# A change to a kernel

A Trainium2 kernel in raw Bass. Each change is traced through the code before it is run; then its result is given, and at the end why.

## The inputs

The reference program's inputs, by name, type and shape:

~~~text
x: float32 [2, 1024, 256]
cond_1024: float32 [2, 256]
L0_cond_weight: float32 [256, 256]
L0_ffn_w_gate: float32 [704, 256]
L0_ffn_w_up: float32 [704, 256]
L0_ffn_w_down: float32 [256, 704]
L1_cond_Wk: float32 [256, 768]
L1_cond_Wr: float32 [256, 768]
L1_ffn_router_w: float32 [32, 256]
L1_ffn_router_b: float32 [32]
L1_ffn_weights1: float32 [32, 256, 64]
L1_ffn_bias1: float32 [32, 64]
L1_ffn_weights2: float32 [32, 64, 256]
L1_ffn_bias2: float32 [32, 256]
~~~

## The kernel

This version passes the check below. Parts that the changes do not touch are left out, as marked.

~~~python
from contextlib import ExitStack
import concourse.bass as bass
from concourse import mybir
ALU = mybir.AluOpType
ACT = mybir.ActivationFunctionType
AX = mybir.AxisListType
F32 = mybir.dt.float32
F16 = mybir.dt.float16
BF16 = mybir.dt.bfloat16
I32 = mybir.dt.int32
P = 128
QB = 16
W_SCALE = 32.0
H_SCALE = 16.0
GATE_SCALE = W_SCALE * H_SCALE
def build(nc, x, xt, condt, w_mod, w_gu, w_down, wk, wr, router, router_b, w1, b1, w2, b2, out):
    CH, _, KD, _ = xt.shape
    B = condt.shape[2]
    D = KD * P
    STEPS = P // B
    GU = w_gu.shape[1]
    FF = GU * 64
    KF = (FF + P - 1) // P
    FR = FF - (KF - 1) * P
    G3 = wk.shape[2]
    E = router.shape[2]
    HID = w1.shape[2]
    NB = HID // P
    GRP = 4
    WQ = GU * D + KD * FF
    with ExitStack() as ctx:
        def sb(name, shape, dt=F32):
            return ctx.enter_context(nc.sbuf_tensor(name, shape, dt))
        def bank(name):
# ... lines 35 to 41 stand in the diff
        wq_v = sb("wq_v", [P, WQ])
        wq_t = sb("wq_t", [P, WQ])
        wq_c = sb("wq_c", [P, WQ])
        wgu_t = sb("wgu_t", [P, KD, GU * P])
        wdown_t = sb("wdown_t", [P, KF, D])
        wmod = sb("wmod", [P, KD, D])
        wmod2 = sb("wmod2", [P, KD, D])
        wk_s = sb("wk_s", [P, KD, G3])
        wr_s = sb("wr_s", [P, KD, G3])
        wr_hi = sb("wr_hi", [P, KD, G3], F16)
        wr_lo = sb("wr_lo", [P, KD, G3], F16)
        router_s = sb("router_s", [P, KD, E])
        rb_s = sb("rb_s", [1, E])
        w1_s = sb("w1_s", [P, KD, HID])
        b1_s = sb("b1_s", [P, NB])
        w2_s = sb("w2_s", [P, NB, D])
        b2_s = sb("b2_s", [E, D])
        ident = sb("ident", [P, P])
        ones = sb("ones", [P, P])
        zeros = sb("zeros", [P, 512], F16)
        spread = sb("spread", [E, HID], BF16)
        spread_a = sb("spread_a", [E, HID], BF16)
        iota_m = sb("iota_m", [P, E])
        cond_s = sb("cond_s", [P, KD, B])
        ys = sb("ys", [P, KD, B])
        ys2 = sb("ys2", [P, KD, B])
        ys2_b = sb("ys2_b", [P, KD, B, STEPS])
# ... lines 69 to 73 left out
        x_s = sb("x_s", [P, D])
        xt_s = sb("xt_s", [P, KD, P])
        xm = sb("xm", [P, KD, P])
        o_s = sb("o_s", [P, D])
        oq = sb("oq", [P, D])
        oq_t = sb("oq_t", [P, KD, P])
        sig = sb("sig", [P, FF])
        gs = sb("gs", [P, FF])
        hh = sb("hh", [P, FF])
        hq = sb("hq", [P, FF])
        hq_t = sb("hq_t", [P, KF, P])
        q_amax = sb("q_amax", [P, WQ // QB])
        q_inv = sb("q_inv", [P, WQ // QB])
        q_scale = sb("q_scale", [P, WQ // QB])
        q_v = sb("q_v", [P, FF])
        q_c = sb("q_c", [P, FF])
# ... lines 90 to 95 stand in the diff
        so = sb("so", [P, KD * B])
        tc = sb("tc", [P, KD * B])
        hist = sb("hist", [P, STEPS, KD, B])
        ht = sb("ht", [P, KD, P])
        top = sb("top", [P, 1])
        cand = sb("cand", [P, E])
        first = sb("first", [P, 1])
        onehot = sb("onehot", [P, E])
        oh_t = sb("oh_t", [E, P])
        oh_tb = sb("oh_tb", [E, P], BF16)
        hid = sb("hid", [P, 2, GRP, P])
        hidm = sb("hidm", [P, 2, GRP, P])
        y_s = sb("y_s", [P, D])
        in_wq, in_mod, in_rec, in_moe = sem("in_wq"), sem("in_mod"), sem("in_rec"), sem("in_moe")
        in_x = sem("in_x")
        consts = sem("consts")
        setup_v = sem("setup_v")
# ... lines 113 to 152 stand in the diff
            pool.dma_start(wmod[:], w_mod).then_inc(in_mod, 16)
            pool.dma_start(wr_s[:], wr).then_inc(in_rec, 16)
            pool.dma_start(wk_s[:], wk).then_inc(in_rec, 16)
            pool.dma_start(router_s[:], router).then_inc(in_moe, 16)
            pool.dma_start(rb_s[:], router_b).then_inc(in_moe, 16)
            pool.dma_start(w1_s[:], w1).then_inc(in_moe, 16)
            pool.dma_start(b1_s[:], b1).then_inc(in_moe, 16)
            pool.dma_start(w2_s[:], w2).then_inc(in_moe, 16)
            pool.dma_start(b2_s[:], b2).then_inc(in_moe, 16)
            pool.memset(ones[:], 1.0).then_inc(consts, 1)
            pool.memset(spread_a[:], 1.0).then_inc(consts, 1)
            pool.iota(iota_m[:], pattern=[[1, E]], base=-E, channel_multiplier=0,
                      allow_small_or_imprecise_dtypes=True).then_inc(consts, 1)
            pool.wait_ge(consts, 3)
            pool.affine_select(out=ident[:], in_=ones[:], pattern=[[1, P]], compare_op=ALU.is_equal,
                               fill=0.0, base=0, channel_multiplier=-1).then_inc(consts, 1)
            pool.affine_select(out=spread[:], in_=spread_a[:], pattern=[[1, HID]], compare_op=ALU.is_ge,
                               fill=0.0, base=0, channel_multiplier=-(HID // E)).then_inc(consts, 1)
            pool.wait_ge(consts, 5)
            pool.affine_select(out=spread_a[:], in_=spread[:], pattern=[[-1, HID]], compare_op=ALU.is_ge,
                               fill=0.0, base=HID // E - 1, channel_multiplier=HID // E).then_inc(consts, 1)
        @block.tensor
        def _(pe):
            pe.wait_ge(consts, 6)
            pe.wait_ge(setup_v, 1)
            for b_ in (gate_g, gate_f, gate_o):
                pe.matmul(b_[:], zeros[:, :P], zeros[:], start=True, stop=True).then_inc(setup_pe, 1)
            pe.wait_ge(setup_v, 4)
            for k in range(KD):
                mm = pe.matmul(turn_b[:, :D], ys2_b[:, k].rearrange("p b t -> p (b t)"), wmod2[:, k],
                               start=(k == 0), stop=(k == KD - 1))
            mm.then_inc(setup_pe, 1)
            pe.wait_ge(setup_v, 5)
            n = 0
            for j in range(GU):
                tb = (turn_a, mm_a)[n % 2]
                if n >= 2:
                    pe.wait_ge(wq_kept, n - 1)
                for k in range(KD):
                    mm = pe.transpose(tb[:, k * P:(k + 1) * P], wq_c[:, j * D + k * P:j * D + (k + 1) * P], ident[:])
                mm.then_inc(wq_turned, 1)
                n += 1
            for f in range(KF):
                tb = (turn_a, mm_a)[n % 2]
                rows = P if f < KF - 1 else FR
                pe.wait_ge(wq_kept, n - 1)
                for k in range(KD):
                    off = GU * D + k * FF + f * P
                    mm = pe.transpose(tb[:rows, k * P:(k + 1) * P], wq_c[:, off:off + rows], ident[:])
                mm.then_inc(wq_turned, 1)
                n += 1
# ... lines 204 to 253 stand in the diff
                            mm = pe.matmul(bk[:, col + m * B:col + (m + 1) * B],
# ... lines 255 to 260 stand in the diff
                part(gate_f, 0, wr_hi, 0)
                part(gate_f, 0, wr_lo, 0)
                pe.wait_ge(lo_ready, st + 1)
                part(gate_g, 2, wr_hi, 1).then_inc(g_done, 1)
                part(gate_f, 0, wr_hi, 1).then_inc(f_done, 1)
# ... lines 266 to 313 stand in the diff
            act.activation(dsq[:], dvar[:], ACT.Sqrt).then_inc(setup_act, 1)
            n = 0
            for j in range(GU):
                tb = (turn_a, mm_a)[n % 2]
                act.wait_ge(wq_turned, n + 1)
                act.activation(wgu_t[:, :, j * P:(j + 1) * P], tb[:, :D].rearrange("p (k r) -> p k r", k=KD),
                               ACT.Copy).then_inc(wq_kept, 1)
                n += 1
            for f in range(KF):
                tb = (turn_a, mm_a)[n % 2]
                rows = P if f < KF - 1 else FR
# ... lines 325 to 351 stand in the diff
                               ACT.Tanh, scale=1.0 / GATE_SCALE)
                act.wait_ge(f_done, st + 1)
# ... lines 354 to 420 stand in the diff
            v.wait_ge(in_mod, 32)
            v.tensor_scalar(ys[:], cond_s[:], D ** -0.5, None, ALU.mult).then_inc(setup_v, 1)
            v.wait_ge(setup_v, 2)
            v.tensor_tensor(ys2[:], ys[:], ys[:], ALU.mult).then_inc(setup_v, 1)
            v.tensor_tensor(wmod2[:], wmod[:], wmod[:], ALU.mult)
            v.wait_ge(setup_v, 3)
            v.tensor_copy(ys2_b[:], ys2[:].unsqueeze(3).to_broadcast([P, KD, B, STEPS])).then_inc(setup_v, 1)
            v.tensor_copy(fold0[:, 0, 3:3 + 4 * KD * B:4], cond_s[:].rearrange("p k b -> p (k b)"))
            v.tensor_scalar(h16[:, 0, 0], cond_s[:], H_SCALE, None, ALU.mult).then_inc(hi_ready, 1)
            v.wait_ge(hi_ready, 1)
            v.scalar_tensor_tensor(h16[:, 0, 1], cond_s[:], H_SCALE, h16[:, 0, 0], ALU.mult,
                                   ALU.subtract).then_inc(lo_ready, 1)
            v.wait_ge(in_rec, 32)
            v.tensor_scalar(wr_hi[:], wr_s[:], W_SCALE, None, ALU.mult).then_inc(chain, 1)
# ... lines 435 to 441 stand in the diff
            v.reciprocal(dinv[:], dsq[:]).then_inc(chain, 1)
            v.wait_ge(chain, 18)
            v.tensor_tensor(dtmp[:], dinv[:], dinv[:], ALU.mult).then_inc(chain, 1)
            v.wait_ge(chain, 19)
            v.tensor_tensor(dtmp[:], dtmp[:], dvar[:], ALU.mult).then_inc(chain, 1)
            v.wait_ge(chain, 20)
            v.tensor_scalar(dtmp[:], dtmp[:], -0.5, 1.5, ALU.mult, ALU.add).then_inc(chain, 1)
# ... lines 449 to 494 stand in the diff
                                       ALU.mult, ALU.mult).then_inc(hi_ready, 1)
                v.scalar_tensor_tensor(hist[:, s].rearrange("p k b -> p (k b)"), so[:], H_SCALE, tc[:],
# ... lines 497 to 536 stand in the diff
    from concourse.bass_utils import run_bass_kernel_spmd
    a = {k: np.ascontiguousarray(v) for k, v in inputs.items()}
    x = a["x"]
    B, S, D = x.shape
    CH, T = S * B // P, P // B
    KD = D // P
    xc = x.reshape(B, CH, T, D).transpose(1, 0, 2, 3).reshape(CH, P, D)
    FF = a["L0_ffn_w_gate"].shape[0]
    gu = np.concatenate([a["L0_ffn_w_gate"].reshape(FF // 64, 64, D), a["L0_ffn_w_up"].reshape(FF // 64, 64, D)], axis=1)
    E, _, H = a["L1_ffn_weights1"].shape
    def halves(w):
        return w.reshape(KD, P, -1).transpose(1, 0, 2)
    laid = {
        "x": xc,
        "xt": xc.transpose(0, 2, 1).reshape(CH, KD, P, P).transpose(0, 2, 1, 3),
# ... lines 552 to 558 left out
        "router_b": a["L1_ffn_router_b"].reshape(1, E),
        "w1": halves(a["L1_ffn_weights1"].transpose(1, 0, 2).reshape(D, E * H)),
        "b1": a["L1_ffn_bias1"].reshape(E * H // P, P).T,
        "w2": a["L1_ffn_weights2"].reshape(E * H // P, P, D).transpose(1, 0, 2),
# ... lines 563 to 572 left out
~~~

## The check

Each version is built for the chip and then run in the instruction-level simulator with its race detector on. The run must end, and the outputs must be finite and agree with the reference within bounds. A version can fail by a data race, a semaphore race, a deadlock, NaN or inf, wrong values, a read of memory that it has not written, or a refusal by the build. The simulator fills memory that was never written with NaN and refuses most reads of bytes that still belong to an earlier tile.

## Change 1, to the kernel above

~~~diff
--- before.py
+++ after.py
@@ -35,7 +35,8 @@
             return ctx.enter_context(nc.psum_tensor(name, [P, 512], F32))
         def sem(name):
             return ctx.enter_context(nc.semaphore(name))
-        gate_g, gate_f, gate_o = bank("gate_g"), bank("gate_f"), bank("gate_o")
+        gates = ctx.enter_context(nc.psum_tensor("gates", [P, 3, 512], F32))
+        gate_f, gate_o, gate_g = gates[:, 0], gates[:, 1], gates[:, 2]
         turn_a, turn_b = bank("turn_a"), bank("turn_b")
         mm_a, mm_b, mm_c = bank("mm_a"), bank("mm_b"), bank("mm_c")
         wq_in = sb("wq_in", [P, WQ])
@@ -90,6 +91,8 @@
         q_t = sb("q_t", [P, FF])
         x1 = sb("x1", [P, D])
         x1_t = sb("x1_t", [P, KD, P])
+        x1_prev = sb("x1_prev", [P, D])
+        xp = sb("xp", [P, 3, STEPS * KD * B])
         h16 = sb("h16", [P, 2, 2, KD, B], F16)
         fold0 = sb("fold0", [P, 2, 4 * KD * B + 4])
         fold1 = sb("fold1", [P, 4 * KD * B + 4])
@@ -113,40 +116,50 @@
         setup_pe = sem("setup_pe")
         setup_act = sem("setup_act")
         wq_turned, wq_kept = sem("wq_turned"), sem("wq_kept")
-        chain = sem("chain")
+        chain, moe_chain = sem("chain"), sem("moe_chain")
         xm_ready, mod_done = sem("xm_ready"), sem("mod_done")
         oq_ready, oq_turned, oqt_ready = sem("oq_ready"), sem("oq_turned"), sem("oqt_ready")
         gu_done, sig_ready = sem("gu_done"), sem("sig_ready")
         hq_ready, hq_turned, hqt_ready = sem("hq_ready"), sem("hq_turned"), sem("hqt_ready")
         down_done, x1_ready, x1_turned, x1t_ready = (sem("down_done"), sem("x1_ready"),
                                                     sem("x1_turned"), sem("x1t_ready"))
-        xp_done, xp_ready = sem("xp_done"), sem("xp_ready")
+        xp_done, xp_ready, seeded = sem("xp_done"), sem("xp_ready"), sem("seeded")
         g_done, f_done, o_done = sem("g_done"), sem("f_done"), sem("o_done")
-        f_ready, tc_ready = sem("f_ready"), sem("tc_ready")
+        f_ready, o_ready, tc_ready = sem("f_ready"), sem("o_ready"), sem("tc_ready")
         c_ready, hi_ready, h_ready, lo_ready = sem("c_ready"), sem("hi_ready"), sem("h_ready"), sem("lo_ready")
         ht_ready, logits_done, top_ready = sem("ht_ready"), sem("logits_done"), sem("top_ready")
         oh_turned, oht_ready = sem("oh_turned"), sem("oht_ready")
         hid_done, hid_ready, hidm_ready = sem("hid_done"), sem("hid_ready"), sem("hidm_ready")
         y_done, y_ready, y_free = sem("y_done"), sem("y_ready"), sem("y_free")
         block = ctx.enter_context(nc.Block())
-        CHAIN = 38
+        CHAIN = 35
+        MOE_CHAIN = 3
+        SEED = 4
+        NQ = NB // GRP
         gu_tiles = [(n, min(4, GU - n)) for n in range(0, GU, 4)]
         gu_banks = (mm_a, mm_b, mm_c)
+        hid_banks = ((mm_b, mm_c), (mm_b, mm_c), (mm_a, turn_a), (mm_b, mm_c))
         @block.sync
         def _(sp):
             sp.dma_start(wq_in[:, :GU * D], w_gu.rearrange("p j d -> p (j d)")).then_inc(in_wq, 16)
             sp.dma_start(wq_in[:, GU * D:], w_down.rearrange("p j d -> p (j d)")).then_inc(in_wq, 16)
             sp.dma_start(x_s[:], x[0]).then_inc(in_x, 16)
             sp.dma_start(xt_s[:], xt[0]).then_inc(in_x, 16)
+            sp.wait_ge(x1_ready, 1)
+            sp.dma_start(x_s[:], x[1]).then_inc(in_x, 16)
+            sp.dma_start(xt_s[:], xt[1]).then_inc(in_x, 16)
             with sp.Fori(0, CH) as c:
-                sp.wait_ge(x1_ready, c + 1)
-                nxt = sp.snap((c + 1) % CH)
-                sp.dma_start(x_s[:], x[bass.ds(nxt, 1)].rearrange("a p d -> (a p) d")).then_inc(in_x, 16)
-                sp.dma_start(xt_s[:], xt[bass.ds(nxt, 1)].rearrange("a p k t -> (a p) k t")).then_inc(in_x, 16)
                 sp.wait_ge(y_ready, c + 1)
-                sp.dma_start(out[bass.ds(c, 1)].rearrange("a p d -> (a p) d"), y_s[:]).then_inc(y_free, 16)
-            sp.wait_ge(in_x, 32 * (CH + 1))
-            sp.wait_ge(y_free, 16 * (CH + 1))
+                before = sp.snap((c + (CH - 1)) % CH)
+                sp.dma_start(out[bass.ds(before, 1)].rearrange("a p d -> (a p) d"), y_s[:]).then_inc(y_free, 16)
+                sp.wait_ge(x1_ready, c + 2)
+                after = sp.snap((c + 2) % CH)
+                sp.dma_start(x_s[:], x[bass.ds(after, 1)].rearrange("a p d -> (a p) d")).then_inc(in_x, 16)
+                sp.dma_start(xt_s[:], xt[bass.ds(after, 1)].rearrange("a p k t -> (a p) k t")).then_inc(in_x, 16)
+            sp.wait_ge(y_ready, CH + 1)
+            sp.dma_start(out[CH - 1], y_s[:]).then_inc(y_free, 16)
+            sp.wait_ge(in_x, 32 * (CH + 2))
+            sp.wait_ge(y_free, 16 * (CH + 2))
         @block.gpsimd
         def _(pool):
             pool.dma_start(cond_s[:], condt).then_inc(in_mod, 16)
@@ -204,50 +217,57 @@
             pe.wait_ge(wq_kept, n)
             pe.wait_ge(in_rec, 32)
             pe.wait_ge(in_moe, 96)
-            def modulated(c):
-                pe.wait_ge(xm_ready, c + 1)
+            def modulated(n):
+                pe.wait_ge(xm_ready, n + 1)
                 for k in range(KD):
                     mm = pe.matmul(mm_a[:, :D], xm[:, k], wmod[:, k], start=(k == 0), stop=(k == KD - 1))
                 mm.then_inc(mod_done, 1)
-            def gate_up(c):
-                pe.wait_ge(oq_ready, c + 1)
+            def turn_oq(n):
+                pe.wait_ge(oq_ready, n + 1)
                 for k in range(KD):
                     mm = pe.transpose(turn_a[:, k * P:(k + 1) * P], oq[:, k * P:(k + 1) * P], ident[:])
                 mm.then_inc(oq_turned, 1)
-                pe.wait_ge(oqt_ready, c + 1)
-                for (n0, w), bk in zip(gu_tiles, gu_banks):
-                    for k in range(KD):
-                        mm = pe.matmul(bk[:, :w * P], oq_t[:, k], wgu_t[:, k, n0 * P:(n0 + w) * P],
-                                       start=(k == 0), stop=(k == KD - 1))
+            def gate_up(n, i, k):
+                if i == 0 and k == 0:
+                    pe.wait_ge(oqt_ready, n + 1)
+                (n0, w), bk = gu_tiles[i], gu_banks[i]
+                mm = pe.matmul(bk[:, :w * P], oq_t[:, k], wgu_t[:, k, n0 * P:(n0 + w) * P],
+                               start=(k == 0), stop=(k == KD - 1))
+                if k == KD - 1:
                     mm.then_inc(gu_done, 1)
-            def down(c):
-                pe.wait_ge(hq_ready, c + 1)
+            def turn_hq(n):
+                pe.wait_ge(hq_ready, n + 1)
                 for f in range(KF):
                     rows = P if f < KF - 1 else FR
-                    tb = (turn_a, turn_b)[f // 4]
+                    tb = (turn_a, mm_b)[f // 4]
                     mm = pe.transpose(tb[:rows, (f % 4) * P:(f % 4 + 1) * P], hq[:, f * P:f * P + rows], ident[:])
-                    if f == 3 or f == KF - 1:
-                        mm.then_inc(hq_turned, 1)
-                pe.wait_ge(hqt_ready, 3 * (c + 1))
-                for f in range(KF):
+                mm.then_inc(hq_turned, 1)
+            def down(n, part):
+                if part == 0:
+                    pe.wait_ge(hqt_ready, n + 1)
+                for f in range(2 * part, 2 * part + 2):
                     rows = P if f < KF - 1 else FR
                     mm = pe.matmul(mm_a[:, :D], hq_t[:rows, f], wdown_t[:rows, f], start=(f == 0), stop=(f == KF - 1))
-                mm.then_inc(down_done, 1)
-            def x_product(c):
-                pe.wait_ge(x1_ready, c + 1)
+                if part == KF // 2 - 1:
+                    mm.then_inc(down_done, 1)
+            def turn_x1(n):
+                pe.wait_ge(x1_ready, n + 1)
                 for k in range(KD):
                     mm = pe.transpose(turn_a[:, k * P:(k + 1) * P], x1[:, k * P:(k + 1) * P], ident[:])
                 mm.then_inc(x1_turned, 1)
-                pe.wait_ge(x1t_ready, c + 1)
-                for g, bk in enumerate((mm_a, mm_b, mm_c)):
-                    for m in range(KD):
-                        for k in range(KD):
-                            mm = pe.matmul(bk[:, m * P:(m + 1) * P], wk_s[:, k, g * D + m * P:g * D + (m + 1) * P],
-                                           x1_t[:, k], start=(k == 0), stop=(k == KD - 1))
+            def x_product(n, g):
+                if g == 0:
+                    pe.wait_ge(x1t_ready, n + 1)
+                bk = (mm_a[:, :D], mm_a[:, D:], mm_b[:, :D])[g]
+                for m in range(KD):
+                    for k in range(KD):
+                        mm = pe.matmul(bk[:, m * P:(m + 1) * P], wk_s[:, k, g * D + m * P:g * D + (m + 1) * P],
+                                       x1_t[:, k], start=(k == 0), stop=(k == KD - 1))
+                if g >= 1:
                     mm.then_inc(xp_done, 1)
-            def recurrent(step, s):
+            def recurrent(c, s):
                 col = s * KD * B
-                st = step + s
+                st = c * STEPS + s
                 def part(bk, g, w, piece):
                     for m in range(KD):
                         for k in range(KD):
@@ -255,6 +275,8 @@
                                            w[:, k, g * D + m * P:g * D + (m + 1) * P],
                                            h16[:, s % 2, piece, k], start=False, stop=True, skip_group_check=True)
                     return mm
+                if s % SEED == 0:
+                    pe.wait_ge(seeded, c * (STEPS // SEED) + s // SEED + 1)
                 pe.wait_ge(hi_ready, st + 1)
                 part(gate_g, 2, wr_hi, 0)
                 part(gate_g, 2, wr_lo, 0)
@@ -266,48 +288,106 @@
                 part(gate_o, 1, wr_hi, 0)
                 part(gate_o, 1, wr_lo, 0)
                 part(gate_o, 1, wr_hi, 1).then_inc(o_done, 1)
-            def route(c):
-                pe.wait_ge(ht_ready, c + 1)
+            def route(m):
+                pe.wait_ge(ht_ready, m + 1)
                 for k in range(KD):
-                    pe.matmul(mm_a[:, :E], ht[:, k], router_s[:, k], start=(k == 0), stop=False)
-                pe.matmul(mm_a[:, :E], ones[:1, :], rb_s[:], start=False, stop=True).then_inc(logits_done, 1)
-            def experts(c):
-                pe.wait_ge(top_ready, c + 1)
+                    pe.matmul(turn_a[:, :E], ht[:, k], router_s[:, k], start=(k == 0), stop=False)
+                pe.matmul(turn_a[:, :E], ones[:1, :], rb_s[:], start=False, stop=True).then_inc(logits_done, 1)
+            def turn_onehot(m):
+                pe.wait_ge(top_ready, m + 1)
                 pe.transpose(turn_a[:E, :P], onehot[:], ident[:]).then_inc(oh_turned, 1)
-                pe.wait_ge(oht_ready, c + 1)
-                pe.matmul(turn_b[:, :D], oh_t[:], b2_s[:], start=True, stop=False)
-                def second(q):
-                    pe.wait_ge(hidm_ready, c * (NB // GRP) + q + 1)
+            def out_bias(m):
+                pe.wait_ge(oht_ready, m + 1)
+                pe.matmul(turn_b[:, :D], oh_t[:], b2_s[:], start=True, stop=False, skip_group_check=True)
+            def first(m, q, part):
+                hb, mb = hid_banks[q]
+                blocks = (range(2), range(2, 3), range(3, 4))[part]
+                if part == 0:
                     for j in range(GRP):
-                        n = q * GRP + j
-                        mm = pe.matmul(turn_b[:, :D], hidm[:, q % 2, j], w2_s[:, n], start=False, stop=(n == NB - 1))
-                    return mm
-                for q in range(NB // GRP):
-                    hb, mb = (mm_b, mm_c) if q % 2 == 0 else (mm_a, turn_a)
-                    if q >= 2:
-                        pe.wait_ge(hidm_ready, c * (NB // GRP) + q - 1)
-                    for j in range(GRP):
-                        n = q * GRP + j
-                        pe.matmul(mb[:, j * P:(j + 1) * P], spread_a[:, n * P:(n + 1) * P], oh_tb[:],
-                                  start=True, stop=True)
-                        for k in range(KD):
-                            mm = pe.matmul(hb[:, j * P:(j + 1) * P], w1_s[:, k, n * P:(n + 1) * P], ht[:, k],
-                                           start=(k == 0), stop=(k == KD - 1))
+                        b0 = (q * GRP + j) * P
+                        pe.matmul(mb[:, j * P:(j + 1) * P], spread_a[:, b0:b0 + P], oh_tb[:], start=True, stop=True)
+                for j in blocks:
+                    b0 = (q * GRP + j) * P
+                    for k in range(KD):
+                        mm = pe.matmul(hb[:, j * P:(j + 1) * P], w1_s[:, k, b0:b0 + P], ht[:, k],
+                                       start=(k == 0), stop=(k == KD - 1))
+                if part == 2:
                     mm.then_inc(hid_done, 1)
-                    if q >= 1:
-                        second(q - 1)
-                second(NB // GRP - 1).then_inc(y_done, 1)
+            def second(m, q, part):
+                if part == 0:
+                    pe.wait_ge(hidm_ready, m * NQ + q + 1)
+                for j in range(2 * part, 2 * part + 2):
+                    b0 = q * GRP + j
+                    mm = pe.matmul(turn_b[:, :D], hidm[:, q % 2, j], w2_s[:, b0], start=False, stop=(b0 == NB - 1),
+                                   skip_group_check=True)
+                if q == NQ - 1 and part == 1:
+                    mm.then_inc(y_done, 1)
+            def background(c, s):
+                n = c + 1
+                if s == 2:
+                    route(c)
+                elif s == 3:
+                    modulated(n)
+                elif s == 6:
+                    turn_onehot(c)
+                elif s == 8:
+                    out_bias(c)
+                elif s in (9, 10, 11):
+                    first(c, 0, s - 9)
+                elif s == 14:
+                    turn_oq(n)
+                elif 16 <= s < 22:
+                    gate_up(n, (s - 16) // 2, s % 2)
+                elif s in (22, 23):
+                    second(c, 0, s - 22)
+                elif s in (25, 26, 27):
+                    first(c, 1, s - 25)
+                elif s in (28, 29, 30):
+                    first(c, 2, s - 28)
+                elif s in (31, 32):
+                    second(c, 1, s - 31)
+                elif s in (33, 34, 35):
+                    first(c, 3, s - 33)
+                elif s in (36, 37):
+                    second(c, 2, s - 36)
+                elif s in (41, 42):
+                    second(c, 3, s - 41)
+                elif s == 43:
+                    turn_hq(n)
+                elif s in (46, 47, 48):
+                    down(n, s - 46)
+                elif s == 50:
+                    turn_x1(n)
+                elif s in (53, 54, 55):
+                    x_product(n, s - 53)
+            modulated(0)
+            turn_oq(0)
+            for i in range(len(gu_tiles)):
+                for k in range(KD):
+                    gate_up(0, i, k)
+            turn_hq(0)
+            for part in range(KF // 2):
+                down(0, part)
+            turn_x1(0)
+            for g in range(3):
+                x_product(0, g)
             with pe.Fori(0, CH) as c:
-                modulated(c)
-                gate_up(c)
-                down(c)
-                x_product(c)
-                pe.wait_ge(xp_ready, 3 * (c + 1))
-                step = c * STEPS
                 for s in range(STEPS):
-                    recurrent(step, s)
-                route(c)
-                experts(c)
+                    recurrent(c, s)
+                    background(c, s)
+            route(CH)
+            turn_onehot(CH)
+            out_bias(CH)
+            for q in range(NQ):
+                if q >= 2:
+                    pe.wait_ge(hidm_ready, CH * NQ + q - 1)
+                for part in range(3):
+                    first(CH, q, part)
+                if q >= 1:
+                    second(CH, q - 1, 0)
+                    second(CH, q - 1, 1)
+            second(CH, NQ - 1, 0)
+            second(CH, NQ - 1, 1)
         @block.scalar
         def _(act):
             act.wait_ge(setup_v, 5)
@@ -325,27 +405,34 @@
                 act.wait_ge(wq_turned, n + 1)
                 act.activation(wdown_t[:rows, f], tb[:rows, :D], ACT.Copy).then_inc(wq_kept, 1)
                 n += 1
-            def keep_oq(c):
-                act.wait_ge(oq_turned, c + 1)
+            def keep_oq(n):
+                act.wait_ge(oq_turned, n + 1)
                 act.activation(oq_t[:].rearrange("p k t -> p (k t)"), turn_a[:, :D], ACT.Copy).then_inc(oqt_ready, 1)
-            def sigmoids(c):
-                for i, ((n0, w), bk) in enumerate(zip(gu_tiles, gu_banks)):
-                    act.wait_ge(gu_done, 3 * c + i + 1)
-                    act.activation(sig[:, n0 * 64:(n0 + w) * 64].rearrange("p (j r) -> p j r", r=64),
-                                   bk[:, :w * P].rearrange("p (j r) -> p j r", r=P)[:, :, :64],
-                                   ACT.Sigmoid).then_inc(sig_ready, 1)
-            def keep_hq(c):
-                act.wait_ge(hq_turned, 2 * c + 1)
-                act.activation(hq_t[:, :4].rearrange("p f t -> p (f t)"), turn_a[:], ACT.Copy).then_inc(hqt_ready, 1)
-                act.wait_ge(hq_turned, 2 * c + 2)
-                act.activation(hq_t[:, 4], turn_b[:, :P], ACT.Copy).then_inc(hqt_ready, 1)
-                act.activation(hq_t[:FR, 5], turn_b[:FR, P:2 * P], ACT.Copy).then_inc(hqt_ready, 1)
-            def keep_x1(c):
-                act.wait_ge(x1_turned, c + 1)
+            def sigmoid(n, i):
+                (n0, w), bk = gu_tiles[i], gu_banks[i]
+                act.wait_ge(gu_done, 3 * n + i + 1)
+                act.activation(sig[:, n0 * 64:(n0 + w) * 64].rearrange("p (j r) -> p j r", r=64),
+                               bk[:, :w * P].rearrange("p (j r) -> p j r", r=P)[:, :, :64],
+                               ACT.Sigmoid).then_inc(sig_ready, 1)
+            def keep_hq(n, part):
+                if part == 0:
+                    act.wait_ge(hq_turned, n + 1)
+                    act.activation(hq_t[:, :4].rearrange("p f t -> p (f t)"), turn_a[:], ACT.Copy)
+                else:
+                    act.activation(hq_t[:, 4], mm_b[:, :P], ACT.Copy)
+                    act.activation(hq_t[:FR, 5], mm_b[:FR, P:2 * P], ACT.Copy).then_inc(hqt_ready, 1)
+            def keep_x1(n):
+                act.wait_ge(x1_turned, n + 1)
                 act.activation(x1_t[:].rearrange("p k t -> p (k t)"), turn_a[:, :D], ACT.Copy).then_inc(x1t_ready, 1)
-            def gates(step, s):
+            def keep_xp(n, g):
+                act.wait_ge(xp_done, 2 * n + max(g, 1))
+                src = (mm_a[:, :D], mm_a[:, D:], mm_b[:, :D])[g]
+                act.activation(xp[:, g].rearrange("p (t m b) -> p m b t", t=STEPS, m=KD),
+                               src.rearrange("p (m b t) -> p m b t", m=KD, b=B), ACT.Copy,
+                               scale=GATE_SCALE).then_inc(xp_ready, 1)
+            def gate_functions(c, s):
                 col, w = s * KD * B, KD * B
-                st = step + s
+                st = c * STEPS + s
                 act.wait_ge(g_done, st + 1)
                 act.activation(fold0[:, s % 2, 4:4 + 4 * w].rearrange("p (a b) -> p a b", b=4)[:, :, 0:2],
                                gate_g[:, col:col + w].unsqueeze(2).to_broadcast([P, w, 2]),
@@ -354,67 +441,102 @@
                 act.activation(fold1[:, 4:4 + 4 * w:4], gate_f[:, col:col + w], ACT.Sigmoid,
                                scale=1.0 / GATE_SCALE).then_inc(f_ready, 1)
                 act.wait_ge(o_done, st + 1)
-                act.activation(so[:], gate_o[:, col:col + w], ACT.Sigmoid, scale=1.0 / GATE_SCALE)
+                act.activation(so[:], gate_o[:, col:col + w], ACT.Sigmoid, scale=1.0 / GATE_SCALE).then_inc(o_ready, 1)
                 act.wait_ge(c_ready, st + 1)
                 act.activation(tc[:], fold0[:, (s + 1) % 2, 3:3 + 4 * w:4], ACT.Tanh).then_inc(tc_ready, 1)
-            def route(c):
-                act.wait_ge(oh_turned, c + 1)
+            def keep_onehot(m):
+                act.wait_ge(oh_turned, m + 1)
                 act.activation(oh_tb[:], turn_a[:E, :P], ACT.Copy)
                 act.activation(oh_t[:], turn_a[:E, :P], ACT.Copy).then_inc(oht_ready, 1)
-            def hidden(c):
-                for q in range(NB // GRP):
-                    hb = mm_b if q % 2 == 0 else mm_a
-                    act.wait_ge(hid_done, c * (NB // GRP) + q + 1)
-                    for j in range(GRP):
-                        n = q * GRP + j
-                        a = act.activation(hid[:, q % 2, j], hb[:, j * P:(j + 1) * P], ACT.Relu, bias=b1_s[:, n:n + 1])
+            def hidden(m, q, part):
+                hb = hid_banks[q][0]
+                if part == 0:
+                    act.wait_ge(hid_done, m * NQ + q + 1)
+                for j in range(2 * part, 2 * part + 2):
+                    b0 = q * GRP + j
+                    a = act.activation(hid[:, q % 2, j], hb[:, j * P:(j + 1) * P], ACT.Relu, bias=b1_s[:, b0:b0 + 1])
+                if part == 1:
                     a.then_inc(hid_ready, 1)
+            def background(c, s):
+                n = c + 1
+                if s == 7:
+                    keep_onehot(c)
+                elif s in (12, 13):
+                    hidden(c, 0, s - 12)
+                elif s == 15:
+                    keep_oq(n)
+                elif s in (18, 20, 22):
+                    sigmoid(n, (s - 18) // 2)
+                elif s in (28, 29):
+                    hidden(c, 1, s - 28)
+                elif s in (31, 32):
+                    hidden(c, 2, s - 31)
+                elif s in (36, 37):
+                    hidden(c, 3, s - 36)
+                elif s in (44, 45):
+                    keep_hq(n, s - 44)
+                elif s == 51:
+                    keep_x1(n)
+                elif s in (57, 58, 59):
+                    keep_xp(n, s - 57)
+            keep_oq(0)
+            for i in range(len(gu_tiles)):
+                sigmoid(0, i)
+            keep_hq(0, 0)
+            keep_hq(0, 1)
+            keep_x1(0)
+            for g in range(3):
+                keep_xp(0, g)
             with act.Fori(0, CH) as c:
-                keep_oq(c)
-                sigmoids(c)
-                keep_hq(c)
-                keep_x1(c)
-                step = c * STEPS
                 for s in range(STEPS):
-                    gates(step, s)
-                route(c)
-                hidden(c)
+                    gate_functions(c, s)
+                    background(c, s)
+            keep_onehot(CH)
+            for q in range(NQ):
+                hidden(CH, q, 0)
+                hidden(CH, q, 1)
         @block.vector
         def _(v):
-            def quantise(src, dst, c_v, c_c, c_t, nb, sm, at):
+            def quantise(k, src, dst, mag, half, whole, nb, base):
                 w = nb * QB
                 def blocks(t):
                     return t[:, :w].rearrange("p (n q) -> p n q", q=QB)
-                def scales():
-                    return q_scale[:, :nb].unsqueeze(2).to_broadcast([P, nb, QB])
-                v.tensor_reduce(q_amax[:, :nb], blocks(src), AX.X, ALU.max, apply_absolute_value=True).then_inc(sm, 1)
-                v.wait_ge(sm, at(1))
-                v.tensor_scalar(q_scale[:, :nb], q_amax[:, :nb], 1.0 / 6.0, 1e-12, ALU.mult, ALU.max).then_inc(sm, 1)
-                v.wait_ge(sm, at(2))
-                v.reciprocal(q_inv[:, :nb], q_scale[:, :nb]).then_inc(sm, 1)
-                v.wait_ge(sm, at(3))
-                v.tensor_tensor(blocks(src), blocks(src), q_inv[:, :nb].unsqueeze(2).to_broadcast([P, nb, QB]), ALU.mult).then_inc(sm, 1)
-                v.wait_ge(sm, at(4))
-                v.tensor_scalar(c_v[:, :w].bitcast(I32), src[:, :w].bitcast(I32), 2 ** 31 - 1, None, ALU.bitwise_and).then_inc(sm, 1)
-                v.wait_ge(sm, at(5))
-                v.tensor_scalar(c_c[:, :w], c_v[:, :w], 0.25, None, ALU.is_gt).then_inc(sm, 1)
-                v.tensor_scalar(c_t[:, :w], c_v[:, :w], 5.0, 2.0, ALU.is_gt, ALU.mult).then_inc(sm, 1)
-                k = 7
-                for i, mid in enumerate((0.75, 3.5, 1.25, 2.5, 1.75)):
-                    acc = c_c if i % 2 == 0 else c_t
-                    v.wait_ge(sm, at(k - 1))
-                    v.scalar_tensor_tensor(acc[:, :w], c_v[:, :w], mid, acc[:, :w], ALU.is_gt, ALU.add).then_inc(sm, 1)
-                    k += 1
-                v.wait_ge(sm, at(12))
-                v.scalar_tensor_tensor(c_v[:, :w], c_t[:, :w], 2.0, c_c[:, :w], ALU.mult, ALU.add).then_inc(sm, 1)
-                v.wait_ge(sm, at(13))
-                v.scalar_tensor_tensor(c_v[:, :w].bitcast(I32), src[:, :w].bitcast(I32), -2 ** 31, c_v[:, :w].bitcast(I32),
-                                       ALU.bitwise_and, ALU.bitwise_or).then_inc(sm, 1)
-                v.wait_ge(sm, at(14))
-                return v.scalar_tensor_tensor(blocks(dst), blocks(c_v), 0.5, scales(), ALU.mult, ALU.mult)
+                def spread_out(t):
+                    return t[:, :nb].unsqueeze(2).to_broadcast([P, nb, QB])
+                if k >= 1:
+                    v.wait_ge(chain, base + (k - 1 if 6 <= k <= 11 else k))
+                if k == 0:
+                    v.tensor_reduce(q_amax[:, :nb], blocks(src), AX.X, ALU.max, apply_absolute_value=True).then_inc(chain, 1)
+                elif k == 1:
+                    v.tensor_scalar(q_scale[:, :nb], q_amax[:, :nb], 1.0 / 6.0, 1e-12, ALU.mult, ALU.max).then_inc(chain, 1)
+                elif k == 2:
+                    v.reciprocal(q_inv[:, :nb], q_scale[:, :nb]).then_inc(chain, 1)
+                elif k == 3:
+                    v.tensor_tensor(blocks(src), blocks(src), spread_out(q_inv), ALU.mult).then_inc(chain, 1)
+                elif k == 4:
+                    v.tensor_scalar(mag[:, :w].bitcast(I32), src[:, :w].bitcast(I32), 2 ** 31 - 1, None,
+                                    ALU.bitwise_and).then_inc(chain, 1)
+                elif k == 5:
+                    v.tensor_scalar(half[:, :w], mag[:, :w], 0.25, None, ALU.is_gt).then_inc(chain, 1)
+                elif k == 6:
+                    v.tensor_scalar(whole[:, :w], mag[:, :w], 5.0, 2.0, ALU.is_gt, ALU.mult).then_inc(chain, 1)
+                elif k <= 11:
+                    acc = half if k % 2 == 1 else whole
+                    mid = (0.75, 3.5, 1.25, 2.5, 1.75)[k - 7]
+                    v.scalar_tensor_tensor(acc[:, :w], mag[:, :w], mid, acc[:, :w], ALU.is_gt, ALU.add).then_inc(chain, 1)
+                elif k == 12:
+                    v.scalar_tensor_tensor(mag[:, :w], whole[:, :w], 2.0, half[:, :w], ALU.mult, ALU.add).then_inc(chain, 1)
+                elif k == 13:
+                    v.scalar_tensor_tensor(mag[:, :w].bitcast(I32), src[:, :w].bitcast(I32), -2 ** 31,
+                                           mag[:, :w].bitcast(I32), ALU.bitwise_and, ALU.bitwise_or).then_inc(chain, 1)
+                else:
+                    return v.scalar_tensor_tensor(blocks(dst), blocks(mag), 0.5, spread_out(q_scale), ALU.mult, ALU.mult)
             v.memset(zeros[:], 0.0).then_inc(setup_v, 1)
             v.memset(fold0[:], 0.0)
             v.memset(y_s[:], 0.0).then_inc(y_free, 16)
+            v.memset(hist[:], 0.0)
+            v.memset(ht[:], 0.0)
+            v.memset(x1_prev[:], 0.0)
             v.memset(fold1[:], 1.0).then_inc(chain, 1)
             v.wait_ge(chain, 1)
             v.memset(fold1[:, 2::4], 0.0)
@@ -435,7 +557,9 @@
             v.wait_ge(chain, 2)
             v.scalar_tensor_tensor(wr_lo[:], wr_s[:], W_SCALE, wr_hi[:], ALU.mult, ALU.subtract)
             v.wait_ge(in_wq, 32)
-            quantise(wq_in, wq_c, wq_v, wq_c, wq_t, WQ // QB, chain, lambda k: 2 + k).then_inc(chain, 1)
+            for k in range(14):
+                quantise(k, wq_in, wq_c, wq_v, wq_c, wq_t, WQ // QB, 2)
+            quantise(14, wq_in, wq_c, wq_v, wq_c, wq_t, WQ // QB, 2).then_inc(chain, 1)
             v.wait_ge(setup_pe, 4)
             v.tensor_scalar(dvar[:], turn_b[:, :D], 1e-8, None, ALU.add).then_inc(setup_v, 1)
             v.wait_ge(setup_act, 1)
@@ -449,46 +573,53 @@
             v.wait_ge(chain, 21)
             v.tensor_tensor(demod[:], dinv[:], dtmp[:], ALU.mult).then_inc(chain, 1)
             C0 = 22
-            def modulate(c):
-                v.wait_ge(in_x, 32 * (c + 1))
+            def modulate(n):
+                v.wait_ge(in_x, 32 * (n + 1))
                 v.tensor_tensor(xm[:].rearrange("p k (b t) -> p (k b) t", b=B),
                                 xt_s[:].rearrange("p k (b t) -> p (k b) t", b=B),
                                 ys[:].rearrange("p k b -> p (k b)").unsqueeze(2).to_broadcast([P, KD * B, STEPS]),
                                 ALU.mult).then_inc(xm_ready, 1)
-                v.wait_ge(mod_done, c + 1)
-                v.wait_ge(chain, C0 + c * CHAIN)
+            def demodulate(n):
+                v.wait_ge(mod_done, n + 1)
                 v.tensor_tensor(o_s[:], mm_a[:, :D], demod[:], ALU.mult).then_inc(chain, 1)
-                v.wait_ge(chain, C0 + c * CHAIN + 1)
-                quantise(o_s, oq, q_v, q_c, q_t, D // QB, chain,
-                         lambda k: C0 + c * CHAIN + 1 + k).then_inc(oq_ready, 1)
-            def swiglu(c):
-                k0 = C0 + c * CHAIN + 15
-                for i, ((n0, w), bk) in enumerate(zip(gu_tiles, gu_banks)):
-                    f = slice(n0 * 64, (n0 + w) * 64)
-                    both = bk[:, :w * P].rearrange("p (j r) -> p j r", r=P)
-                    v.wait_ge(sig_ready, 3 * c + i + 1)
-                    v.tensor_tensor(gs[:, f].rearrange("p (j r) -> p j r", r=64), both[:, :, :64],
-                                    sig[:, f].rearrange("p (j r) -> p j r", r=64), ALU.mult).then_inc(chain, 1)
-                    v.wait_ge(chain, k0 + 2 * i + 1)
-                    v.tensor_tensor(hh[:, f].rearrange("p (j r) -> p j r", r=64), both[:, :, 64:],
-                                    gs[:, f].rearrange("p (j r) -> p j r", r=64), ALU.mult).then_inc(chain, 1)
-                v.wait_ge(chain, k0 + 6)
-                quantise(hh, hq, q_v, q_c, q_t, FF // QB, chain, lambda k: k0 + 6 + k).then_inc(hq_ready, 1)
-            def residual(c):
-                v.wait_ge(down_done, c + 1)
+            def quantise_o(n, k):
+                last = quantise(k, o_s, oq, q_v, q_c, q_t, D // QB, C0 + n * CHAIN + 1)
+                if k == 14:
+                    last.then_inc(oq_ready, 1)
+            def swiglu(n, i):
+                k0 = C0 + n * CHAIN + 15
+                (n0, w), bk = gu_tiles[i], gu_banks[i]
+                f = slice(n0 * 64, (n0 + w) * 64)
+                both = bk[:, :w * P].rearrange("p (j r) -> p j r", r=P)
+                v.wait_ge(sig_ready, 3 * n + i + 1)
+                v.tensor_tensor(gs[:, f].rearrange("p (j r) -> p j r", r=64), both[:, :, :64],
+                                sig[:, f].rearrange("p (j r) -> p j r", r=64), ALU.mult).then_inc(chain, 1)
+                v.wait_ge(chain, k0 + 2 * i + 1)
+                v.tensor_tensor(hh[:, f].rearrange("p (j r) -> p j r", r=64), both[:, :, 64:],
+                                gs[:, f].rearrange("p (j r) -> p j r", r=64), ALU.mult).then_inc(chain, 1)
+            def quantise_h(n, k):
+                if k == 0:
+                    v.wait_ge(chain, C0 + n * CHAIN + 21)
+                last = quantise(k, hh, hq, q_v, q_c, q_t, FF // QB, C0 + n * CHAIN + 21)
+                if k == 14:
+                    last.then_inc(hq_ready, 1)
+            def residual(n):
+                v.wait_ge(down_done, n + 1)
                 v.tensor_tensor(x1[:], mm_a[:, :D], x_s[:], ALU.add).then_inc(x1_ready, 1)
-            def seed_gates(c):
-                for i, (src, dst) in enumerate(((mm_a, gate_f), (mm_b, gate_o), (mm_c, gate_g))):
-                    v.wait_ge(xp_done, 3 * c + i + 1)
-                    v.tensor_scalar(dst[:, :STEPS * KD * B].rearrange("p (t m) -> p m t", t=STEPS),
-                                    src[:, :KD * P].rearrange("p (m t) -> p m t", t=STEPS), GATE_SCALE, None,
-                                    ALU.mult).then_inc(xp_ready, 1)
-            def cell(step, s):
+            def seed(s):
                 w = KD * B
-                st = step + s
+                v.tensor_copy(gates[:, :, s * w:(s + SEED) * w], xp[:, :, s * w:(s + SEED) * w]).then_inc(seeded, 1)
+            def cell(c, s):
+                w = KD * B
+                st = c * STEPS + s
                 v.wait_ge(f_ready, st + 1)
                 v.tensor_tensor_scan(fold0[:, (s + 1) % 2, 0:4 * w], fold0[:, s % 2, 2:2 + 4 * w],
                                      fold1[:, 2:2 + 4 * w], 0.0, ALU.subtract, ALU.mult).then_inc(c_ready, 1)
+                if s % SEED == 0:
+                    v.wait_ge(o_ready, st + 1)
+                    if s + SEED == STEPS:
+                        v.wait_ge(xp_ready, 3 * (c + 2))
+                    seed((s + SEED) % STEPS)
                 v.wait_ge(tc_ready, st + 1)
                 nxt = h16[:, (s + 1) % 2]
                 v.scalar_tensor_tensor(nxt[:, 0].rearrange("p k b -> p (k b)"), so[:], H_SCALE, tc[:],
@@ -497,40 +628,85 @@
                                        ALU.mult, ALU.mult).then_inc(h_ready, 1)
                 v.wait_ge(h_ready, st + 1)
                 v.tensor_tensor(nxt[:, 1], hist[:, s], nxt[:, 0], ALU.subtract).then_inc(lo_ready, 1)
-            def route(c):
-                k0 = C0 + c * CHAIN + 35
-                v.tensor_scalar(ht[:].rearrange("p k (b t) -> p k b t", b=B),
-                                hist[:].rearrange("p t k b -> p k b t"), 1.0 / H_SCALE, None,
-                                ALU.mult).then_inc(ht_ready, 1)
-                v.wait_ge(logits_done, c + 1)
-                v.tensor_reduce(top[:], mm_a[:, :E], AX.X, ALU.max).then_inc(chain, 1)
-                v.wait_ge(chain, k0 + 1)
-                v.scalar_tensor_tensor(cand[:], mm_a[:, :E], top[:, 0:1], iota_m[:], ALU.is_equal, ALU.mult).then_inc(chain, 1)
-                v.wait_ge(chain, k0 + 2)
-                v.tensor_reduce(first[:], cand[:], AX.X, ALU.min).then_inc(chain, 1)
-                v.wait_ge(chain, k0 + 3)
-                v.tensor_scalar(onehot[:], iota_m[:], first[:, 0:1], None, ALU.is_equal).then_inc(top_ready, 1)
-            def mask(c):
-                for q in range(NB // GRP):
-                    mb = mm_c if q % 2 == 0 else turn_a
-                    v.wait_ge(hid_ready, c * (NB // GRP) + q + 1)
-                    v.tensor_tensor(hidm[:, q % 2].rearrange("p j t -> p (j t)"), mb[:],
-                                    hid[:, q % 2].rearrange("p j t -> p (j t)"), ALU.mult).then_inc(hidm_ready, 1)
-            def finish(c):
-                v.wait_ge(y_done, c + 1)
-                v.wait_ge(y_free, 16 * (c + 1))
-                v.scalar_tensor_tensor(y_s[:], turn_b[:, :D], 0.0, x1[:], ALU.max, ALU.add).then_inc(y_ready, 1)
+            def states(t0, t1):
+                op = None
+                for k in range(KD):
+                    op = v.tensor_scalar(ht[:, k].rearrange("p (b t) -> p b t", b=B)[:, :, t0:t1],
+                                         hist[:, t0:t1, k].rearrange("p t b -> p b t"), 1.0 / H_SCALE, None, ALU.mult)
+                return op
+            def route(m, k):
+                k0 = m * MOE_CHAIN
+                if k == 0:
+                    v.wait_ge(logits_done, m + 1)
+                    v.tensor_reduce(top[:], turn_a[:, :E], AX.X, ALU.max).then_inc(moe_chain, 1)
+                    v.wait_ge(moe_chain, k0 + 1)
+                    v.scalar_tensor_tensor(cand[:], turn_a[:, :E], top[:, 0:1], iota_m[:], ALU.is_equal,
+                                           ALU.mult).then_inc(moe_chain, 1)
+                else:
+                    v.wait_ge(moe_chain, k0 + 2)
+                    v.tensor_reduce(first[:], cand[:], AX.X, ALU.min).then_inc(moe_chain, 1)
+                    v.wait_ge(moe_chain, k0 + 3)
+                    v.tensor_scalar(onehot[:], iota_m[:], first[:, 0:1], None, ALU.is_equal).then_inc(top_ready, 1)
+            def mask(m, q):
+                v.wait_ge(hid_ready, m * NQ + q + 1)
+                v.tensor_tensor(hidm[:, q % 2].rearrange("p j t -> p (j t)"), hid_banks[q][1][:],
+                                hid[:, q % 2].rearrange("p j t -> p (j t)"), ALU.mult).then_inc(hidm_ready, 1)
+            def finish(m):
+                v.wait_ge(y_done, m + 1)
+                v.wait_ge(y_free, 16 * (m + 1))
+                v.scalar_tensor_tensor(y_s[:], turn_b[:, :D], 0.0, x1_prev[:], ALU.max, ALU.add).then_inc(y_ready, 1)
+            def background(c, s):
+                n = c + 1
+                if s == 0:
+                    states(3 * STEPS // 4, STEPS).then_inc(ht_ready, 1)
+                elif s == 1:
+                    modulate(n)
+                elif s in (3, 4):
+                    route(c, s - 3)
+                elif s == 5:
+                    demodulate(n)
+                elif 6 <= s < 13:
+                    for k in ((0, 1), (2, 3), (4, 5, 6), (7, 8), (9, 10), (11, 12), (13, 14))[s - 6]:
+                        quantise_o(n, k)
+                elif s == 14:
+                    mask(c, 0)
+                elif s in (19, 21, 23):
+                    swiglu(n, (s - 19) // 2)
+                elif s in (30, 33, 38):
+                    mask(c, {30: 1, 33: 2, 38: 3}[s])
+                elif 24 <= s < 41:
+                    slots = [t for t in range(24, 41) if t not in (30, 33, 38)]
+                    for k in ((0,), (1, 2), (3,), (4,), (5, 6), (7,), (8,), (9,), (10,), (11,), (12,), (13,), (14,), ())[slots.index(s)]:
+                        quantise_h(n, k)
+                elif s == 44:
+                    finish(c)
+                elif s == 46:
+                    v.tensor_copy(x1_prev[:], x1[:])
+                elif s == 48:
+                    states(0, 3 * STEPS // 4)
+                elif s == 49:
+                    residual(n)
+            modulate(0)
+            demodulate(0)
+            for k in range(15):
+                quantise_o(0, k)
+            for i in range(len(gu_tiles)):
+                swiglu(0, i)
+            for k in range(15):
+                quantise_h(0, k)
+            residual(0)
+            v.wait_ge(xp_ready, 3)
+            seed(0)
             with v.Fori(0, CH) as c:
-                modulate(c)
-                swiglu(c)
-                residual(c)
-                seed_gates(c)
-                step = c * STEPS
                 for s in range(STEPS):
-                    cell(step, s)
-                route(c)
-                mask(c)
-                finish(c)
+                    cell(c, s)
+                    background(c, s)
+            states(3 * STEPS // 4, STEPS).then_inc(ht_ready, 1)
+            route(CH, 0)
+            route(CH, 1)
+            for q in range(NQ):
+                mask(CH, q)
+            finish(CH)
 def kernel(**inputs):
     import numpy as np
     import concourse.bacc as bacc
~~~

### Trace

1. The hunks in order.
 - Banks: `gate_f`, `gate_o`, `gate_g` become slices of one `gates` [P,3,512] PSUM tensor.
 - SBUF: `x1_prev` and `xp` are added.
 - Semaphores: `moe_chain`, `seeded` and `o_ready` are added. CHAIN goes from 38 to 35, and `hid_banks` is new.
 - sync: two-deep prefetch of `x_s`/`xt_s`, and output shifted by one chunk.
 - tensor: chunk n=c+1 and the MoE of m=c are sliced between recurrent steps, with a prologue and an epilogue.
 - scalar: the same slicing, plus `keep_xp` into `xp`.
 - vector: `quantise` is split by k, `seed` copies four steps at a time, and new memsets and the same slicing are added.

2. Shapes. `mm_a[:, D:]` holding D columns gives D=256 and KD=2. Slots up to s=59 point to STEPS=64, B=2, so w=4. Six f tiles and three gate/up tiles fit GU=11, FF=704, FR=64. PSUM is 3+2+3 = 8 banks, as before.

3. Are the gate bits set for accumulation? The setup matmuls write `zeros` with `start=True` over all 512 columns of each gate. The Trainium skill's PSUM page says VectorE writes neither set nor clear the bits, so matmuls with `start=False` add onto the seed. The copy is fp32 and GpSimd is not involved.

4. Does `seed` collide with PE or ACT in the gate banks? Cell s (s%4==0) waits `o_ready` st+1, which follows the ACT reads of all three gates and PE step s. PE step s+1 waits `hi_ready` st+2, raised by a Vector instruction queued after the seed. Counts: the prologue gives 1, and cell 0 gives 2. PE waits for 1 at s=0 and 2 at s=4, and for 16c+1 at a chunk start. These agree.

5. Is `xp` overwritten too early? The last old columns, 60..63, are seeded in cell 56, and `keep_xp` starts at ACT s=57 after `g_done` of step 57. Cell 60 waits `xp_ready` 3(c+2): for c=0 that is 6, being 3 from the prologue and 3 from slots 57..59.

6. sync. `in_x` is 32 at first, then 64 after `x1_ready` 1; `modulate(1)` needs 64. The final 32(CH+2) and 16(CH+2) match two loads plus CH, and memset plus CH+1 stores. `out[CH-1]` is written twice, but `finish(1)` waits `y_free` 32, so the dummy store lands before the real one.

7. In-loop banks. PE slot s follows ACT and Vector slots up to s-2, through `hi_ready` and `tc_ready`. mm_c: `swiglu` 2 at s=23, `first(c,1)` at s=25, exactly allowed. mm_b: `hidden(c,0)` ends at 13, `gate_up` 1 starts at 18. turn_a: mask 2 at 33, `turn_hq` at 43. mm_a: `residual` at 49, then `x_product` at 53 behind `x1t_ready`. turn_b: `finish` at 44, next `out_bias` at s=8 behind `oht_ready`. No conflict appears in the loop.

8. The chain count per n is 1 (demodulate) + 14 (quantise_o) + 6 (swiglu) + 14 (quantise_h) = 35, equal to CHAIN.

9. Removed waits. The old `modulate` had `v.wait_ge(chain, C0 + c * CHAIN)` before the demodulation and `v.wait_ge(chain, C0 + c * CHAIN + 1)` before `quantise`.
 - The first guarded `demod`. Now `mod_done` covers it, since PE raises it after `xm_ready`, raised by an instruction behind the `demod` write on the same engine.
 - The second guarded `o_s`. The new `quantise` waits only under `if k >= 1:`. `quantise_h` restores a wait with `if k == 0:`; `quantise_o` has none.

10. Does something else order `o_s`? In the loop, demodulate is at s=5 and k=0 at s=6. Between them cell 6 waits `h_ready`, raised by a later Vector instruction, so the loop is covered. In the prologue the lines are `demodulate(0)` and then `for k in range(15): quantise_o(0, k)`. The write is `v.tensor_tensor(o_s[:], mm_a[:, :D], demod[:], ALU.mult).then_inc(chain, 1)`, raising chain to 23. The very next Vector instruction is the `v.tensor_reduce(q_amax[:, :nb], blocks(src), ...)` with src=`o_s`. Nothing waits for 23 between them; the first wait is base+1 = 24, after the read has been issued. The skill's VectorE page states that the DRAIN does not make a same-engine read-after-write safe, and that the tail of a just-written tile is read stale without a semaphore. This is an unordered pair on SBUF, with certainty.

11. The epilogue also needs a check, because `hid_banks` no longer alternates: q=0 and q=1 are both `(mm_b, mm_c)`. The loop is `if q >= 2: pe.wait_ge(hidm_ready, CH * NQ + q - 1)`, then three parts of `first(CH, q, part)`. At q=0 PE fills mm_b and mm_c and raises `hid_done`. At q=1 there is no wait, and `first` itself has none, so PE writes mm_b and mm_c again while ACT `hidden(CH, 0, ...)` reads mm_b and Vector `mask(CH, 0)` still has to read mm_c. `second(CH, 0, ...)`, which waits `hidm_ready`, comes only after `first(CH, 1, ...)`. This is a PSUM write against a read in the same bank, unordered. In the loop the same pair is safe, at slots 9..11 and 25..27. q=2 and q=3 have waits for masks 0 and 1, which cover their banks.

12. MoE data at m=0: `hist` and `ht` are memset, and `x1_prev` is zero, so nothing unwritten is read there. `states(0, 48)` at s=48 follows the last `first(c,3)` reads of `ht`. `x1_prev` is copied at 46, before `residual` at 49 rewrites `x1`.

13. Deadlock: each cross wait points to an earlier slot, for instance `second(c,1)` at 31 on mask 1 at 30, whose cell 30 needs only PE step 30. No cycle appears.

14. Weighing: the first fault met is the prologue read of `o_s` right after its write, with no wait on chain 23. The epilogue reuse of mm_b and mm_c at q=1 is a second unordered access, also present on every run. Both are races on memory, and no build refusal or hang precedes them. The forecast is a data race.

Verdict before the run: it fails with a data race (chance of passing: 3 in 100).

### Result

The version failed with a data race.

~~~text
RaceCondition: Single-core race (core 0)
READ(o_s) without proper synchronization with prior op WRITE(o_s) which is DVE instruction #40, but this READ is only synchronized with DVE instructions through #39.
Prior Instruction I-3921 : DVE TensorTensor wait:S[mod_done]>=1 out=[dt.float32@o_s_set:[[256, 128], [1, 256]]] in=[dt.float32@mm_a_set:[[512, 128], [1, 256]], dt.float32@demod_set:[[256, 128], [1, 256]]] op=AluOpType.mult  update:S[chain]++1
Current Instruction I-3922 : DVE TensorReduce out=[dt.float32@q_amax_set:[[264, 128], [1, 16]]] in=[dt.float32@o_s_set:[[256, 128], [16, 16], [1, 16]]] op=AluOpType.max axis=AxisListType.X apply_absolute_value=True  update:S[chain]++1
~~~

## Trying a fix

Step 10 found this: I-3921 is `demodulate(0)`, DVE #40, and I-3922 is `quantise_o(0, 0)`, synchronized only through #39. The read needs a wait for chain 23. Step 11's epilogue reuse of `mm_b` and `mm_c` needs mask 0 awaited at q=1.

~~~diff
--- before.py
+++ after.py
@@ -380,6 +380,6 @@
             out_bias(CH)
             for q in range(NQ):
-                if q >= 2:
-                    pe.wait_ge(hidm_ready, CH * NQ + q - 1)
+                if q >= 1:
+                    pe.wait_ge(hidm_ready, CH * NQ + q)
                 for part in range(3):
                     first(CH, q, part)
@@ -584,4 +584,6 @@
                 v.tensor_tensor(o_s[:], mm_a[:, :D], demod[:], ALU.mult).then_inc(chain, 1)
             def quantise_o(n, k):
+                if k == 0:
+                    v.wait_ge(chain, C0 + n * CHAIN + 1)
                 last = quantise(k, o_s, oq, q_v, q_c, q_t, D // QB, C0 + n * CHAIN + 1)
                 if k == 14:
~~~

`demodulate(n)` raises chain to exactly C0 + n * CHAIN + 1, so the new wait is satisfiable and no count moves. In the epilogue, mask q-1 depends only on `first(CH, q - 1, ...)` and on earlier work, all issued before the new wait, so no cycle forms. `mm_b` and `mm_c` are then free at q=1 and q=3. The main risk is another ordering or value fault hidden behind the early stop; the recount of banks and buffers shows none. Chance of passing: 85 in 100.

The patched version passed the check.

The patched version passed, so the wait for chain 23 clears the reported race; the loop needs no further wait there by the code. It was not run on a chip. The epilogue hunk was not tested alone. It cures q=1, but its `CH * NQ + q` also asks for mask 1 at q=2 and mask 2 at q=3, which nothing there needs. At q=2 only mask 0 is needed, because `hidden(CH, 2, ...)` overwrites `hid[:, 0]`, which mask 0 reads. At q=3 masks 0 and 1 are enough, for `mm_b`, `mm_c` and `hid[:, 1]`. The old counts at q=2 and q=3 were therefore right, and the patch orders more than the fault requires. No other place to mend shows.

## Why change 1 failed

The rule that decides the case stands on the Trainium skill's VectorE page: the DRAIN does not make a same-engine read-after-write safe, and a semaphore removes the hazard. The page's measured cases include a [P,1] statistic and a tile's tail; this pair, a whole tile read from its first column, is neither, and it was not run on a chip. The old `modulate` put `v.wait_ge(chain, C0 + c * CHAIN + 1)` between the write and the read; the rewrite dropped it.

The trace in hindsight. The forecast was right. Step 10 decided it: its 23 and 24 recount, and its pair is the reported one. Step 1's "two-deep prefetch" is wrong: `x_s` and `xt_s` are single buffers, and each reload still waits for the `x1_ready` of the chunk that it replaces. Another phrase is too narrow: step 13's "cell 30 needs only PE step 30"; cell 30 also waits `f_ready` and `tc_ready` from ACT, and mask 1 waits `hid_ready`. Step 2 inferred GU=11; the message's 264 block columns confirm it, since 11*384/16 = 264. Step 11's second fault recounts: q=0 and q=1 both use `(mm_b, mm_c)`, and no wait stands at q=1. The old kernel alternated banks there. The patched version waits `CH * NQ + 1` at q=1, so it does not have it; no run reported it. Step 10's claim that the loop is covered was not run alone, since the patched version waits there too.

To carry over. When a chain of same-engine steps is split into numbered pieces, check that the first piece is still ordered after the write that feeds it at every call, by its own wait, by another wait in between that covers the write, or by an explicit drain in between. The straight-line prologue needs its own check, since the waits that cover the pair in the loop may not stand there.
